# A change to a kernel

A Trainium2 kernel in raw Bass. Each change is traced through the code before it is run; then its result is given, and at the end why.

## The inputs

The reference program's inputs, by name, type and shape:

~~~text
x: float32 [16, 128, 128]
ctx_1024: float32 [16, 120, 128]
L0_attn_wq_c: float32 [128]
L0_attn_wq_b: float32 [128]
L0_attn_wk_c: float32 [128]
L0_attn_wk_b: float32 [128]
L0_attn_wv_c: float32 [128]
L0_attn_wv_b: float32 [128]
L0_attn_wo_c: float32 [128]
L0_attn_wo_b: float32 [128]
L0_xattn_w_sim: float32 [384]
L0_xattn_b_sim: float32 [1]
L0_xattn_W_qv: float32 [512, 128]
L0_xattn_b_qv: float32 [128]
L0_ffn_gate_w: float32 [8, 128]
L0_ffn_gate_b: float32 [8]
L0_ffn_w1: float32 [8, 128, 512]
L0_ffn_b1: float32 [8, 512]
L0_ffn_w3: float32 [8, 128, 512]
L0_ffn_b3: float32 [8, 512]
L0_ffn_w2: float32 [8, 256, 128]
L0_ffn_b2: float32 [8, 128]
L0_ffn_sw1: float32 [128, 512]
L0_ffn_sb1: float32 [512]
L0_ffn_sw3: float32 [128, 512]
L0_ffn_sb3: float32 [512]
L0_ffn_sw2: float32 [256, 128]
L0_ffn_sb2: float32 [128]
~~~

## The kernel

This version passes the check below. Parts that the changes do not touch are left out, as marked.

~~~python
from contextlib import ExitStack
import numpy as np
import concourse.bass as bass
from concourse import mybir
F32 = mybir.dt.float32
F32R = mybir.dt.float32r
BF16 = mybir.dt.bfloat16
I32 = mybir.dt.int32
ALU = mybir.AluOpType
ACT = mybir.ActivationFunctionType
AX = mybir.AxisListType
P = 128
B = 16
D = 128
NC = 120
NC1 = NC + 1
H, HD = 16, 8
E = 8
I2, I = 512, 256
G4 = 4
NG = B // G4
U = 4
HG = H // U
RQ = 3 * HD
RM = RQ + 2
SCALE = float(HD) ** -0.5
EPS = 1e-5
ALPHA, LIMIT = 1.702, 7.0
BIG = 1e30
SG = 2
NA = B - G4 * SG
NR = (2 * B * P + E * (P - 1)) // P
NE = (2 * (NG - 1) * G4 * P - E * (P - 1)) // P
NT = NR + NA
BROWS = ((E + 1) * I2 // P, (E + 1) * I2 // P, (E + 1) * D // P)
LEAD = 7
GROUP_STEPS = {-4: 0, -2: 1, 2: 2}
SPILL_SLOTS = (-1, 3)
FIRST_SLOT, LAST_SLOT = -G4 * U - 4, 72
EARLY = (7,)
MIDDLE = (5, 6)
PREP_SLOT = -11
X_SLOTS = {-7: 1, 1: 2, 9: 3}
BIAS_SLOTS = {7: 0, 11: 1, 15: 2}
SHARED_SLOT, SHARED_SLOTS, SHARED_DOWN = 25, 20, 9
PAD_LOAD = 11
LAST_ROUTING = {6: (0,), 7: (1,), 8: (2,), 9: (3,), 10: (4, 5), 11: (6,), 12: (7,), 13: (8,)}
LAST_COUNT, LAST_TILES = 11, 14
LAST_SCATTER = {3: (0, 1), 4: (2,), 5: (3,), 6: (4, 5), 7: (6,), 8: (7,)}
RING, XRING = 4, 8
XW = D + 2
CAP = B * P + P
DUMMY = E * CAP
TOKENS = B * P
SMALL = 10
LATE_COUNT, COUNT_STEP = 7, 13
ROUTE_STEPS = 10
UP_SLOTS = {**{15 + 4 * e: e for e in range(E - 2)}, 67: E - 2, 68: E - 1}
DOWN_SLOTS = {17 + 4 * k: (2 * k, 2 * k + 1) for k in range(E // 2)}
ROUTE_SLOT = 25
FFN_SLOT = 67
EARLY_TILES = ROUTE_SLOT + G4 * U * (NG - 2) + ROUTE_STEPS - 1
def decoder_layer(nc, x, ctx_1024, wq_c, wq_b, wk_c, wk_b, wv_c, wv_b, wo_c, wo_b, w_sim, b_sim, W_qv, b_qv,
                  gate_w, gate_b, w1, b1, w3, b3, w2, b2, sw1, sb1, sw3, sb3, sw2, sb2, out):
    circ_scr = nc.dram_tensor("circ_scr", (4, 2 * D), F32)
    bias_scr = nc.dram_tensor("bias_scr", (3, sum(BROWS), P), BF16)
    parts_scr = nc.dram_tensor("parts_scr", (NG, 2, H, 3, HD, G4 * P), F32)
    xs = nc.dram_tensor("xs", (DUMMY + P, XW), F32)
    ys = nc.dram_tensor("ys", (2 * TOKENS, D), F32)
    ctx = ExitStack()
    with ctx:
        def sb(name, shape, dt=F32):
            return ctx.enter_context(nc.sbuf_tensor(name, shape, dt))
        def ps(name, shape):
            return ctx.enter_context(nc.psum_tensor(name, shape, F32))
        def sem(name):
            return ctx.enter_context(nc.semaphore(name))
        ident = sb("ident", [P, P])
        before = sb("before", [P, P])
        ones = sb("ones", [P, P])
# ... lines 81 to 93 left out
        bo_row = sb("bo_row", [P, D])
        bqv_row = sb("bqv_row", [P, D])
        gateb_row = sb("gateb_row", [P, E])
        ctx_sb = sb("ctx_sb", [NC1, B, D])
        wqv = sb("wqv", [P, 4, D])
        wsim = sb("wsim", [P, 3])
        bsim = sb("bsim", [P, 1])
# ... lines 101 to 112 left out
        X = sb("X", [P, B, D])
        X2 = sb("X2", [P, B, XW])
        X2T = sb("X2T", [P, 2, P])
        XT = sb("XT", [P, 2, G4 * P])
# ... lines 117 to 122 left out
        Vz = sb("Vz", [P, 2, HG, U, 32])
        PT = sb("PT", [P, 4, HG * P])
        negmax = sb("negmax", [P, 2, H])
        max_pad = sb("max_pad", [P, P], F32R)
        max_parts = max_pad[:, 0:2 * H].rearrange("p (k h) -> p k h", k=2)
        ident_r = sb("ident_r", [P, P], F32R)
        maxT = sb("maxT", [2 * H, 2, P])
        inv_den = sb("inv_den", [P, 2, P])
        attnT = sb("attnT", [P, 2, P])
        XB = sb("XB", [P, 2, D])
        R = sb("R", [P, 2, D])
        stats = sb("stats", [P, 2, 6])
        meanvar = sb("meanvar", [P, 2, 2])
        vareps = sb("vareps", [P, 2])
        rstd = sb("rstd", [P, 2])
        stats2 = sb("stats2", [P, 2, 6])
        meanvar2 = sb("meanvar2", [P, 2, 2])
        vareps2 = sb("vareps2", [P, 2])
        rstd2 = sb("rstd2", [P, 2])
        X1 = sb("X1", [P, 2, D])
        X1T = sb("X1T", [P, 2, P])
        X1B = sb("X1B", [P, 2, D])
        Aexp = sb("Aexp", [P, 2, NC])
        Asum = sb("Asum", [P, 2])
        Ainv = sb("Ainv", [P, 2])
        A = sb("A", [P, 2, NC1])
        AT = sb("AT", [NC1, 2, P])
        top = sb("top", [1, 2])
        batt = sb("batt", [P, 2, P])
        batt_sum = sb("batt_sum", [1, 2])
        batt_inv = sb("batt_inv", [P, 2])
        batt_col = sb("batt_col", [P, 2])
        hqT = sb("hqT", [P, 2, P])
        hq_x = sb("hq_x", [P, 2, P])
        hc = sb("hc", [P, 2])
        wx = sb("wx", [P, 2, D])
        logit = sb("logit", [P, B, E])
        rexp = sb("rexp", [P, G4, E])
        biased = sb("biased", [P, G4, E])
        cand = sb("cand", [P, G4, E])
        both = sb("both", [P, G4, E])
        pick = sb("pick", [P, 2, G4, E])
        picked_of = sb("picked_of", [P, 2, G4, E])
# ... lines 166 to 185 left out
        XR = sim_add[:].rearrange("p b j -> p (b j)")[:, 0:XRING * XW].rearrange("p (r x) -> p r x", r=XRING)
        XH = sb("XH", [P, 2, 3 * P])
# ... lines 188 to 196 left out
        YO = sim_rhs[:].rearrange("p b j -> p (b j)")[:, 0:RING * D].rearrange("p (r x) -> p r x", r=RING)
        Z = X
        Y = [t[:].bitcast(F32).rearrange("p k j (c n) -> p (k j c) n", n=D) for t in (Qst, Kst)]
# ... lines 200 to 209 left out
        pX = ps("pX", [P, 2, 512])
        s_x = [sem(f"s_x{g}") for g in range(NG)]
        s_circw = sem("s_circw")
        s_circ = sem("s_circ")
        s_small = sem("s_small")
        s_qkb = sem("s_qkb")
        s_ctx = sem("s_ctx")
# ... lines 217 to 233 left out
        s_out = sem("s_out")
        c_pool = sem("c_pool")
        c_ident = sem("c_ident")
        c_flip = sem("c_flip")
        circ_ps, circ_sb = sem("circ_ps"), sem("circ_sb")
        c_zero = sem("c_zero")
        c_kdiag = sem("c_kdiag")
        c_v = sem("c_v")
        c_pad = sem("c_pad")
        c_identr = sem("c_identr")
        c_bias = sem("c_bias")
        xT_ps, xT_sb = sem("xT_ps"), sem("xT_sb")
        qk_ps, hi_sb, lo_sb = sem("qk_ps"), sem("hi_sb"), sem("lo_sb")
        v_ps, v_sb = sem("v_ps"), sem("v_sb")
        xb_sb = sem("xb_sb")
        s_ps, max_sb = sem("s_ps"), sem("max_sb")
        mx_parts = sem("mx_parts")
        mxT_ps, mxT_sb = sem("mxT_ps"), sem("mxT_sb")
        sT_ps, p_sb, pv_ps = sem("sT_ps"), sem("p_sb"), sem("pv_ps")
        inv_sb, attn_sb = sem("inv_sb"), sem("attn_sb")
        o_ps, mv_sb, ve_sb, rs_sb, x1_sb = (sem(n) for n in ("o_ps", "mv_sb", "ve_sb", "rs_sb", "x1_sb"))
        x1T_ps, x1T_sb, x1b_sb = sem("x1T_ps"), sem("x1T_sb"), sem("x1b_sb")
        sim_ps, nm_sb, ae_sb, ai_sb, a_sb = (sem(n) for n in ("sim_ps", "nm_sb", "ae_sb", "ai_sb", "a_sb"))
        aT_ps, top_sb, be_sb, bi_sb, aT_sb = (sem(n) for n in ("aT_ps", "top_sb", "be_sb", "bi_sb", "aT_sb"))
        hq_ps, hq_sb, hqx_sb = sem("hq_ps"), sem("hq_sb"), sem("hqx_sb")
        hc_ps, hc_sb, wx_sb = sem("hc_ps"), sem("hc_sb"), sem("wx_sb")
        x2_ps, mv2_sb, ve2_sb, rs2_sb, x2_sb = (sem(n) for n in ("x2_ps", "mv2_sb", "ve2_sb", "rs2_sb", "x2_sb"))
        x2T_ps, x2T_sb = sem("x2T_ps"), sem("x2T_sb")
        gwT_ps, gwT_sb = sem("gwT_ps"), sem("gwT_sb")
        cT_ps, cT_sb, sr_sb = (sem(n) for n in ("cT_ps", "cT_sb", "sr_sb"))
        bias_step = sem("bias_step")
        lg_ps, lg_sb, rt, rlog_sb, rexp_sb, picked, cnt_ps, cnt_sb, slots_sb, tab_sb, pad_sb, marked = (
            sem(n) for n in ("lg_ps", "lg_sb", "rt", "rlog_sb", "rexp_sb", "picked", "cnt_ps", "cnt_sb", "slots_sb", "tab_sb", "pad_sb", "marked"))
        t_ps, xh_sb, a_ps, b_ps, up1_sb, prod_sb = (sem(n) for n in ("t_ps", "xh_sb", "a_ps", "b_ps", "up1_sb", "prod_sb"))
        g_sb, lin_gate_sb, th_sb, h_sb, y_ps, y_sb = (sem(n) for n in ("g_sb", "lin_gate_sb", "th_sb", "h_sb", "y_ps", "y_sb"))
        f1_sb, f3_sb, fs_sb, fm_sb, fv_sb, fr_sb, fo_sb, fo2_sb = (
            sem(n) for n in ("f1_sb", "f3_sb", "fs_sb", "fm_sb", "fv_sb", "fr_sb", "fo_sb", "fo2_sb"))
        block = ctx.enter_context(nc.Block())
        def chain_steps(n):
            t, j = n // U, n % U
            found = [(t - 2, 4 + j)] + ([(t - 3, 8)] if j == 0 else [])
            if j:
                found.append((t - 1, j))
            return [(b, k) for b, k in found if 0 <= b < B]
        def group_step(n):
            for g in range(NG):
                if n - G4 * U * (g - 1) in GROUP_STEPS:
                    return g, GROUP_STEPS[n - G4 * U * (g - 1)]
            return None
        def count_step(g):
            return COUNT_STEP if g < NG - 2 else LATE_COUNT
        def scatter_slot(g):
            return G4 * U * g + ROUTE_SLOT + count_step(g) + 3
        def scatters(g, n):
            i = n - scatter_slot(g)
            if g == NG - 2 and i >= G4:
                return [k for k in (2 * i - G4, 2 * i - G4 + 1) if k < 2 * G4]
            return [i] if 0 <= i < 2 * G4 else []
        def logit_bank(b):
            return pM[:, 0:E] if b < B - 2 else pX[:, b % 2, 0:E]
        def count_bank(g):
            return pM[:, 0:2 * G4 * E] if g < NG - 1 else pX[:, 1, 0:2 * G4 * E]
        def sum_bank(b):
            g, c = divmod(b, G4)
            if g == NG - 1 and c >= 2:
                return pT[:, 0, (c - 2) * D:(c - 1) * D]
            return (pX, pS)[g // 2][:, g % 2, c * D:(c + 1) * D]
        def sum_pieces(g):
            first = g * G4
            if g < NG - 1:
                return [((pX, pS)[g // 2][:, g % 2, :], slice(first, first + G4))]
            return [(pS[:, 1, 0:2 * D], slice(first, first + 2)), (pT[:, 0, 0:2 * D], slice(first + 2, first + G4))]
        def shared_batch(pos):
            return G4 * SG + pos
        def shared_use(n):
            g, i = divmod(n - SHARED_SLOT, SHARED_SLOTS)
            if not 0 <= g < SG or i % 2 or i == 16:
                return None
            return (g, 8) if i == 2 * SHARED_DOWN else (g, i // 2)
        def x2T(b):
            return x2_of[b // G4][:, qcols(b)] if b < G4 * SG else X2T[:, b % 2, :]
        def scat_sem(g):
            return s_scat_last if g == NG - 1 else s_scat
        def qcols(b):
            return slice((b % G4) * P, (b % G4 + 1) * P)
        @block.sync
        def _(sp):
# ... lines 321 to 323 left out
            def load_x(g):
                sp.dma_start(X[:, G4 * g:G4 * g + G4, :], x[G4 * g:G4 * g + G4].rearrange("b s d -> s b d")).then_inc(s_x[g], 16)
# ... lines 326 to 332 left out
            small = [(bv_row[:], bass.AP(wv_b.tensor, 0, [[0, P], [1, D]])), (bo_row[:], bass.AP(wo_b.tensor, 0, [[0, P], [1, D]])),
                     (bqv_row[:], bass.AP(b_qv.tensor, 0, [[0, P], [1, D]])), (gateb_row[:], bass.AP(gate_b.tensor, 0, [[0, P], [1, E]])),
                     (wqv[:], W_qv.rearrange("(k p) n -> p k n", p=P)),
                     (bsim[0:1, :], b_sim.rearrange("(p o) -> p o", o=1)), (gw_sb[:], gate_w)]
            small += [(wsim[:, k:k + 1], w_sim[k * P:(k + 1) * P].rearrange("(p o) -> p o", o=1)) for k in range(3)]
            for to, src in small:
                sp.dma_start(to, src).then_inc(s_small, 16)
            def spill(g, i):
                sp.wait_ge(lo_sb, 2 * g + i + 1)
                for r, part in enumerate(((0, 0, 1), (0, 1, 0))[i]):
                    sp.dma_start(parts_scr.ap()[g, i, :, r], (qk_hi, qk_lo)[part][:, i, :].bitcast(F32)).then_inc(s_parts[i], 16)
            def parts_of(b, i, hg, batches=1):
                return parts_scr.ap()[b // G4, i, U * hg:U * (hg + 1), :, :, (b % G4) * P:(b % G4 + batches) * P].rearrange(
                    "h r d n -> (r d) h n")
            def q_stack(h):
                if h == 0:
                    sp.wait_ge(c_pool, 1)
                if h >= 2:
                    sp.wait_ge(s_ps, 2 * U * (h - 1))
                sp.wait_ge(s_parts[0], 48 * (h // 2 + 1))
                for hg in range(HG):
                    sp.dma_start(Qst[32 * hg:32 * hg + RQ, h % 2, :, :].bitcast(F32),
                                 parts_of(2 * h, 0, hg, 2)).then_inc(s_qst[h % 2], 16)
            def k_stack(h):
                if h >= 2:
                    sp.wait_ge(sT_ps, 2 * U * (h - 1))
                sp.wait_ge(s_parts[1], 48 * (h // 2 + 1))
                for hg in range(HG):
                    sp.dma_start(Kst[32 * hg:32 * hg + RQ, h % 2, :, :].bitcast(F32),
                                 parts_of(2 * h, 1, hg, 2)).then_inc(s_kst[h % 2], 16)
            def k_diag(b):
                if b == 0:
                    sp.wait_ge(c_kdiag, 1)
                if b >= 2:
                    sp.wait_ge(s_ps, U * (b - 1))
                sp.wait_ge(s_parts[1], 48 * (b // G4 + 1))
                for hg in range(HG):
                    sp.dma_start(Kdiag[32 * hg:32 * hg + RQ, b % 2, :, hg, :].bitcast(F32),
                                 parts_of(b, 1, hg)).then_inc(s_kdiag[b % 2], 16)
            def q_diag(b):
                if b == 0:
                    sp.wait_ge(c_pool, 2)
                if b >= 2:
                    sp.wait_ge(sT_ps, U * (b - 1))
                sp.wait_ge(s_parts[0], 48 * (b // G4 + 1))
                for hg in range(HG):
                    sp.dma_start(Qdiag[32 * hg:32 * hg + RQ, b % 2, :, hg, :].bitcast(F32),
                                 parts_of(b, 0, hg)).then_inc(s_qdiag[b % 2], 16)
            def max_rows(b):
                sp.wait_ge(mxT_sb, b + 1)
                if b >= 2:
                    sp.wait_ge(sT_ps, U * (b - 1))
                for part in range(2):
                    sp.dma_start(Qdiag[RQ + part:RQ + part + 1, b % 2, :, :, :].rearrange("p j g n -> p (j g) n").bitcast(F32),
                                 maxT[H * part:H * (part + 1), b % 2, :]).then_inc(s_maxrow[b % 2], 16)
            def up_weights(e, done):
                a, c = (w1[e], w3[e]) if e < E else (sw1, sw3)
                sp.dma_start(W1[:, e * I2:(e + 1) * I2], a).then_inc(done, 16)
                sp.dma_start(W3[:, e * I2:(e + 1) * I2], c).then_inc(done, 16)
            def down_weights(e, done):
                sp.dma_start(W2[:, e * I:(e + 1) * I].rearrange("p (k n) -> p k n", k=2),
                             (w2[e] if e < E else sw2).rearrange("(k p) n -> p k n", p=P)).then_inc(done, 16)
            def load(r):
                row = sp.value_load(row_of[0:1, bass.ds(r, 1)], min_val=0, max_val=DUMMY)
                if r >= XRING:
                    q = r - XRING
                    sp.wait_ge(t_ps, NA + q + 1)
                    sp.wait_ge(s_ysc[q % RING], 16 * (q // RING + 1))
                sp.dma_start(XR[:, r % XRING, :], xs.ap()[bass.ds(row, P), :]).then_inc(s_load[r % XRING], 16)
# ... lines 402 to 478 left out
        def _(pool):
            pool.memset(bsim[:], 0.0).then_inc(c_zero, 1)
            pool.memset(ident[:], 0.0).then_inc(c_ident, 1)
            pool.memset(ctx_sb[0:1], 0.0).then_inc(c_pad, 1)
            pool.memset(flip, 0.0).then_inc(c_flip, 1)
            pool.memset(ones[:], 1.0)
            pool.memset(pad_row[:], 0.0).then_inc(c_zero, 1)
            pool.wait_ge(c_ident, 1)
            pool.affine_select(out=ident[:], in_=ident[:], compare_op=ALU.not_equal, fill=1.0, base=0,
                               pattern=[[-1, P]], channel_multiplier=1).then_inc(c_ident, 1)
            pool.wait_ge(c_flip, 1)
            pool.affine_select(out=flip, in_=flip, compare_op=ALU.not_equal, fill=1.0, base=1 - P,
# ... lines 491 to 522 left out
            def root(ag, ve, rs, mv, out_ve, out_rs, b):
                p = b % 2
                pool.wait_ge(ag, 2 * (b + 1))
                pool.tensor_scalar(out_ve[:, p:p + 1], mv[:, p, 1:2], EPS, None, ALU.add).then_inc(ve, 1)
                pool.wait_ge(ve, b + 1)
                pool.tensor_tensor(out_rs[:, p:p + 1], out_ve[:, p:p + 1], neg_half[:], ALU.pow).then_inc(rs, 1)
            def mark(g, k):
                if k == 0:
                    pool.wait_ge(slots_sb, g + 1)
                    pool.wait_ge(x2_sb, G4 * (g + 1))
                else:
                    pool.wait_ge(scat_sem(g), 16 * G4 * (2 * g + 1 if g < NG - 1 else 1))
                rows = X2[:, g * G4:(g + 1) * G4, :]
                pool.tensor_copy(rows[:, :, D:D + 1].rearrange("p b o -> p (b o)").bitcast(I32), dest[:, k, g * G4:(g + 1) * G4])
                pool.tensor_copy(rows[:, :, D + 1:D + 2].rearrange("p b o -> p (b o)"),
                                 weight[:, k, g * G4:(g + 1) * G4]).then_inc(marked, 1)
                pool.wait_ge(marked, 2 * g + k + 1)
            def scatter(g, i):
                k, b = i // G4, g * G4 + i % G4
                if i % G4 == 0:
                    mark(g, k)
                pool.indirect_dma_start(xs.ap(), bass.IndirectOffsetOnAxis(ap=slot[:, k, b:b + 1], axis=0),
                                        X2[:, b, :], None).then_inc(scat_sem(g), 16)
            def add_shared(g):
                if g < SG:
                    pool.wait_ge(f_out, 9 * (g + 1))
                else:
                    pool.wait_ge(y_sb, G4 * (g - SG + 1))
                pool.tensor_tensor(Z[:, g * G4:(g + 1) * G4, :], Z[:, g * G4:(g + 1) * G4, :], X2[:, g * G4:(g + 1) * G4, 0:D],
                                   ALU.add).then_inc(f1_sb, 1)
            for n in range(FIRST_SLOT, LAST_SLOT + 1):
                for b, k in chain_steps(n):
                    p = b % 2
                    if k == 1:
                        root(mv_sb, ve_sb, rs_sb, meanvar, vareps, rstd, b)
                    elif k == 2:
                        pool.wait_ge(x1_sb, b + 1)
                        if b >= 2:
                            pool.wait_ge(x2_ps, b - 1)
                        pool.tensor_tensor(X1B[:, p, :], X1[:, p, :], bqv_row[:], ALU.add).then_inc(x1b_sb, 1)
                    elif k == 5:
                        pool.wait_ge(hq_sb, b + 1)
                        pool.tensor_tensor(hq_x[:, p, :], X1T[:, p, :], hqT[:, p, :], ALU.mult).then_inc(hqx_sb, 1)
                    elif k == 7:
                        root(mv2_sb, ve2_sb, rs2_sb, meanvar2, vareps2, rstd2, b)
                for g in range(NG - 1):
                    for i in scatters(g, n):
                        scatter(g, i)
                if n % U == 0 and 0 <= n // U < B:
                    b = n // U
                    if b == 0:
                        pool.wait_ge(s_small, 16 * SMALL)
                    if b % G4 == 0:
                        pool.wait_ge(s_x[b // G4], 16)
                    if b >= 2:
                        pool.wait_ge(o_ps, b - 1)
                    pool.tensor_tensor(XB[:, b % 2, :], X[:, b, :], bo_row[:], ALU.add).then_inc(xb_sb, 1)
                for g in range(SG):
                    if n == SHARED_SLOT + SHARED_SLOTS * g + 2 * SHARED_DOWN + 4:
                        add_shared(g)
                if n == 24:
                    pool.wait_ge(s_biasf, 96)
                    pool.tensor_copy(bparts[:, 0, :], bias_f[:]).then_inc(bias_step, 1)
                    for part in (1, 2):
                        pool.wait_ge(bias_step, 2 * part - 1)
                        pool.tensor_tensor(bias_f[:], bias_f[:], bparts[:, part - 1, :], ALU.subtract).then_inc(bias_step, 1)
                        pool.wait_ge(bias_step, 2 * part)
                        pool.tensor_copy(bparts[:, part, :], bias_f[:]).then_inc(bias_step, 1)
            def place(i):
                pool.wait_ge(y_sb, NA + 1 + i)
                pool.indirect_dma_start(ys.ap(), bass.IndirectOffsetOnAxis(ap=XR[:, i % XRING, D:D + 1].bitcast(I32), axis=0),
                                        YO[:, i % RING, :], None, bounds_check=2 * TOKENS - 1,
                                        oob_is_err=False).then_inc(s_ysc[i % RING], 16)
            for g in range(SG, NG):
                add_shared(g)
# ... lines 598 to 613 left out
        def _(act):
            def context(q):
                act.wait_ge(cT_ps, q + 1)
                act.wait_ge(sr_sb, q + 1)
                act.activation(sim_add[:, 4 * q:4 * q + 4, :], pX[:, q % 2, 0:4 * NC1].rearrange("p (b j) -> p b j", b=4)[:, :, 1:NC1],
                               ACT.Identity, bias=bsim[:], scale=wsim[:, 1:2]).then_inc(cT_sb, 1)
# ... lines 620 to 634 left out
            def exps(u):
                act.wait_ge(sT_ps, u + 1)
                if u >= 3:
                    act.wait_ge(pv_ps, u - 2)
                act.activation(PT[:, u % 3, :], pT[:, 0, :], ACT.Exp, scale=SCALE).then_inc(p_sb, 1)
            def chain(b, k):
                p = b % 2
                if k == 2:
                    act.wait_ge(x1T_ps, b + 1)
                    act.copy(X1T[:, p, :], pX[:, p, 0:P]).then_inc(x1T_sb, 1)
                elif k == 3:
                    act.wait_ge(nm_sb, b + 1)
# ... lines 647 to 685 left out
            def copy_logits(b):
                act.wait_ge(lg_ps, b + 1)
                act.copy(logit[:, b, :], logit_bank(b)).then_inc(lg_sb, 1)
            def front(n):
# ... lines 690 to 709 left out
                if shared_use(n - 1):
                    shared_up(*shared_use(n - 1))
            def tile(m, p, i, first=False, tanh=True, up=True, y=True):
                act.wait_ge(t_ps, m + 2)
                if first:
# ... lines 715 to 731 left out
            def tile_static(m):
                tile(m, m % 2, m - 2 - NA, first=m < 2, tanh=1 <= m <= NT, up=0 <= m < NT, y=m >= 2)
            def route_exp(g):
                act.wait_ge(rlog_sb, g + 1)
                act.activation(rexp[:], logit[:, g * G4:(g + 1) * G4, :], ACT.Exp).then_inc(rexp_sb, 1)
            act.wait_ge(c_ident, 2)
            act.copy(ident_r[:], ident[:]).then_inc(c_identr, 1)
            for n in range(FIRST_SLOT, LAST_SLOT + 1):
                if n == PREP_SLOT:
# ... lines 741 to 762 left out
        def _(dve):
            def context(q):
                dve.wait_ge(cT_ps, q + 1)
                dve.tensor_scalar(sim_rhs[:, 4 * q:4 * q + 4, :], pX[:, q % 2, 0:4 * NC1].rearrange("p (b j) -> p b j", b=4)[:, :, 1:NC1],
                                  wsim[:, 2:3], wsim[:, 0:1], ALU.mult, ALU.add).then_inc(sr_sb, 1)
            def group(g, k):
                if k:
                    i = k - 1
                    dve.wait_ge(hi_sb, 2 * g + i + 1)
                    dve.scalar_tensor_tensor(out=qk_lo[:, i, :], in0=pM[:], scalar=qk_bias[:, i:i + 1],
                                             in1=qk_hi[:, i, :].bitcast(F32), op0=ALU.add, op1=ALU.subtract).then_inc(lo_sb, 1)
            def values(b):
                dve.wait_ge(v_ps, b + 1)
                if b == 0:
                    dve.wait_ge(c_v, 1)
                if b >= 2:
                    dve.wait_ge(pv_ps, U * (b - 1))
                to = bass.AP(Vz, (b % 2) * HG * U * 32, [[2 * HG * U * 32, P], [U * 32, HG], [32 + HD, U], [1, HD]])
                dve.tensor_tensor(to, pM[:, 0:D].rearrange("p (g j d) -> p g j d", g=HG, j=U),
                                  bv_row[:].rearrange("p (g j d) -> p g j d", g=HG, j=U), ALU.add).then_inc(v_sb, 1)
            def row_max(u):
# ... lines 784 to 788 left out
                if j == U - 1:
# ... lines 790 to 796 left out
                    dve.tensor_tensor(max_parts[:, 1, :], negmax[:, b % 2, :], max_parts[:, 0, :].bitcast(F32),
                                      ALU.subtract).then_inc(mx_parts, 1)
            def denominators(b):
                dve.wait_ge(pv_ps, U * (b + 1))
                dve.reciprocal(inv_den[:, b % 2, :], pO[:, P:2 * P]).then_inc(inv_sb, 1)
            def attention_out(b):
                p = b % 2
                dve.wait_ge(inv_sb, b + 1)
                dve.tensor_tensor(attnT[:, p, :], pO[:, 0:P], inv_den[:, p, :], ALU.mult).then_inc(attn_sb, 1)
            def norm_stats(b, st, mv, s_src, s_mv):
                p = b % 2
                dve.wait_ge(s_src, b + 1)
                dve.bn_stats(st[:, p, :], pX[:, p, 0:D]).then_inc(s_mv, 1)
                dve.wait_ge(s_mv, 2 * b + 1)
                dve.bn_aggr(mv[:, p, :], st[:, p, :]).then_inc(s_mv, 1)
            def chain_a(b, k):
                p = b % 2
                if k == 1:
                    norm_stats(b, stats, meanvar, o_ps, mv_sb)
                elif k == 3:
                    dve.wait_ge(sim_ps, b + 1)
                    dve.tensor_reduce(out=A[:, p, 0:1], in_=pX[:, p, 0:NC], axis=AX.X, op=ALU.max,
                                      negate=True).then_inc(nm_sb, 1)
                elif k == 4:
                    dve.wait_ge(aT_ps, b + 1)
                    dve.tensor_reduce(out=top[:, p:p + 1], in_=pX[0:1, p, 0:P], axis=AX.X, op=ALU.min).then_inc(top_sb, 1)
                elif k == 6:
                    dve.wait_ge(hc_sb, b + 1)
                    dve.scalar_tensor_tensor(out=wx[:, p, :], in0=wqv[:, 3, :], scalar=hc[:, p:p + 1], in1=wqv[:, 0, :],
                                             op0=ALU.mult, op1=ALU.add).then_inc(wx_sb, 1)
                elif k == 7:
                    norm_stats(b, stats2, meanvar2, x2_ps, mv2_sb)
            def chain_b(b, k):
                p = b % 2
                if k == 1:
                    dve.wait_ge(rs_sb, b + 1)
                    dve.tensor_scalar(X1[:, p, :], pX[:, p, 0:D], meanvar[:, p, 0:1], rstd[:, p:p + 1], ALU.subtract,
                                      ALU.mult).then_inc(x1_sb, 1)
                elif k == 3:
                    dve.wait_ge(ae_sb, b + 1)
                    dve.reciprocal(Ainv[:, p:p + 1], Asum[:, p:p + 1]).then_inc(ai_sb, 1)
                    dve.wait_ge(ai_sb, b + 1)
                    dve.tensor_scalar(A[:, p, 1:NC1], Aexp[:, p, :], Ainv[:, p:p + 1], None, ALU.mult).then_inc(a_sb, 1)
                elif k == 7:
                    dve.wait_ge(rs2_sb, b + 1)
                    dve.tensor_scalar(X2[:, b, 0:D], pX[:, p, 0:D], meanvar2[:, p, 0:1], rstd2[:, p:p + 1], ALU.subtract,
                                      ALU.mult).then_inc(x2_sb, 1)
            def front(n):
                steps = chain_steps(n)
# ... lines 846 to 886 left out
            def shared_hidden(g, i):
                c, step = i // 4, i % 4
                done = 9 * g + i
                if i < 8 and step == 3:
                    dve.wait_ge(f_th, 2 * g + c + 1)
                    dve.scalar_tensor_tensor(out=lin_g, in0=hidT[c], scalar=1.0, in1=lin_g, op0=ALU.add,
                                             op1=ALU.mult).then_inc(f_lin, 1)
                    dve.wait_ge(f_out, done + 1)
                    dve.tensor_scalar(lin_l, lin_l, LIMIT, -LIMIT, ALU.min, ALU.max).then_inc(f_lin, 1)
                    dve.wait_ge(f_lin, 2 * (2 * g + c + 1))
                    dve.scalar_tensor_tensor(out=hidT[c], in0=lin_l, scalar=1.0, in1=lin_g, op0=ALU.add,
                                             op1=ALU.mult).then_inc(f_hid, 1)
# ... lines 899 to 912 left out
            def link(ins):
                steps_done[0] += 1
                ins.then_inc(rt, 1)
                dve.wait_ge(rt, steps_done[0])
            def over_e(t):
                return t[:].rearrange("p (b o) -> p b o", o=1).to_broadcast([P, G4, E])
            def of_e(t):
                return bass.AP(t, 0, [[E, P], [0, G4], [1, E]])
            def over_k(t):
                return bass.AP(t, 0, [[G4 * E, P], [0, 2], [E, G4], [1, E]])
            def largest(g):
                dve.wait_ge(lg_sb, G4 * (g + 1))
                if g:
                    dve.wait_ge(rexp_sb, g)
                here = logit[:, g * G4:(g + 1) * G4, :]
                link(dve.tensor_reduce(out=rtop[:], in_=here, axis=AX.X, op=ALU.max))
                dve.tensor_tensor(here, here, over_e(rtop), ALU.subtract).then_inc(rlog_sb, 1)
            def choose_a(src):
                link(dve.tensor_reduce(out=rtop[:], in_=src[:], axis=AX.X, op=ALU.max))
                link(dve.tensor_tensor(cand[:], src[:], over_e(rtop), ALU.is_ge))
                link(dve.tensor_tensor(cand[:], cand[:], of_e(iota8), ALU.mult))
            def choose_b(k):
                link(dve.tensor_reduce(out=rtop[:], in_=cand[:], axis=AX.X, op=ALU.min))
                link(dve.tensor_tensor(pick[:, k], of_e(iota8), over_e(rtop), ALU.is_equal))
            def softmax_and_bias(g):
                dve.wait_ge(rexp_sb, g + 1)
                link(dve.tensor_reduce(out=rtop[:], in_=rexp[:], axis=AX.X, op=ALU.add))
                link(dve.reciprocal(rinv[:], rtop[:]))
                link(dve.tensor_tensor(biased[:], rexp[:], over_e(rinv), ALU.mult))
                link(dve.tensor_tensor(biased[:], biased[:], of_e(gateb_row), ALU.add))
            def weights(g):
                link(dve.tensor_tensor(picked_of[:], pick[:], over_k(rexp), ALU.mult))
                link(dve.tensor_reduce(out=weight_f[:], in_=picked_of[:], axis=AX.X, op=ALU.add))
                link(dve.scalar_tensor_tensor(out=weight[:, :, g * G4:(g + 1) * G4], in0=weight_f[:], scalar=0.5,
                                              in1=bass.AP(rinv, 0, [[G4, P], [0, 2], [1, G4]]), op0=ALU.mult, op1=ALU.mult))
            def first_rows(g):
                bank = count_bank(g).rearrange("p (k b e) -> p k b e", k=2, b=G4)
                link(dve.tensor_copy(first_row[:, 0, :], region[:] if g == 0 else first_row[:, G4, :]))
                dve.wait_ge(cnt_ps, g + 1)
                for c in range(G4):
                    link(dve.tensor_tensor(first_row[:, c + 1, :], first_row[:, c, :], bank[:, 1, c, :], ALU.add))
                dve.tensor_tensor(cand[:], bank[:, 0], first_row[:, 0:G4, :], ALU.add).then_inc(cnt_sb, 1)
            def choice_rows(g):
                dve.wait_ge(cnt_sb, g + 1)
                link(dve.tensor_tensor(picked_of[:], pick[:], over_k(cand), ALU.mult))
                link(dve.tensor_reduce(out=slot_f[:], in_=picked_of[:], axis=AX.X, op=ALU.add))
                dve.tensor_copy(slot[:, :, g * G4:(g + 1) * G4], slot_f[:]).then_inc(slots_sb, 1)
            def padding_rows():
                dve.tensor_copy(pad_start[:], first_row[0:1, G4, :]).then_inc(pad_sb, 1)
            def round_tiles(half):
                link(dve.tensor_tensor(total[:], first_row[:, G4, :], region[:], ALU.subtract))
                link(dve.tensor_scalar(tiles[:], total[:], 1.0 / P, half, ALU.mult, ALU.add))
                link(dve.tensor_scalar(tiles[:], tiles[:], float(3 << 22), None, ALU.add))
                link(dve.tensor_scalar(tiles[:], tiles[:], float(3 << 22), None, ALU.subtract))
            def first_tiles():
                link(dve.tensor_tensor_scan(tiles_cum[:], ones[:, 0:E], tiles[:], 0.0, ALU.mult, ALU.add))
                link(dve.tensor_tensor(total[:], tiles_cum[:], tiles[:], ALU.subtract))
                link(dve.memset(start[:, E:E + 1], float(DUMMY)))
                link(dve.scalar_tensor_tensor(out=start[:, 0:E], in0=total[:], scalar=float(-P), in1=region[:], op0=ALU.mult, op1=ALU.add))
            def early_tiles():
                round_tiles(-(P - 1) / (2.0 * P))
                first_tiles()
                link(dve.tensor_scalar(used[:], total[:], -1.0, float(NE), ALU.mult, ALU.add))
                link(dve.tensor_tensor(used[:], used[:], tiles[:], ALU.min))
                link(dve.tensor_scalar(used[:], used[:], 0.0, None, ALU.max))
                link(dve.tensor_tensor(step[:], start[:, 1:E + 1], start[:, 0:E], ALU.subtract))
            def late_counts():
                round_tiles((P - 1) / (2.0 * P))
                link(dve.tensor_tensor(tiles[:], tiles[:], used[:], ALU.subtract))
            def late_tiles():
                first_tiles()
                link(dve.scalar_tensor_tensor(out=start[:, 0:E], in0=used[:], scalar=float(P), in1=start[:, 0:E], op0=ALU.mult, op1=ALU.add))
                link(dve.tensor_tensor(step[:], start[:, 1:E + 1], start[:, 0:E], ALU.subtract))
            def tile_experts(first, n):
                link(dve.tensor_tensor(past[:, 0:n], iota_t[:, 0:n].rearrange("p (t o) -> p t o", o=1).to_broadcast([1, n, E]),
                                       bass.AP(tiles_cum, 0, [[E, 1], [0, n], [1, E]]), ALU.is_ge))
                link(dve.tensor_reduce(out=tab_f[:, 0:n], in_=past[:, 0:n], axis=AX.X, op=ALU.add))
                link(dve.tensor_scalar(expert_of[:, NA + first:NA + first + n], tab_f[:, 0:n], float(E - 1), None, ALU.min))
            def tile_rows(first, n):
                link(dve.tensor_tensor(past_step[:, 0:n], past[:, 0:n], bass.AP(step, 0, [[E, 1], [0, n], [1, E]]), ALU.mult))
                link(dve.tensor_reduce(out=row_f[:, 0:n], in_=past_step[:, 0:n], axis=AX.X, op=ALU.add))
                link(dve.scalar_tensor_tensor(out=row_f[:, 0:n], in0=row_f[:, 0:n], scalar=start[0:1, 0:1], in1=iota_rows[:, 0:n],
                                              op0=ALU.add, op1=ALU.add))
                dve.tensor_scalar(row_of[:, first:first + n], row_f[:, 0:n], float(DUMMY), None, ALU.min).then_inc(tab_sb, 1)
# ... lines 997 to 1018 left out
            def final_stats(g):
                dve.wait_ge(f3_sb, g + 1)
                for c in range(G4):
                    dve.bn_stats(stats3[:, g * G4 + c, :], sum_bank(g * G4 + c)).then_inc(fs_sb, 1)
                for c in range(G4):
                    dve.wait_ge(fs_sb, g * G4 + c + 1)
                    dve.bn_aggr(meanvar3[:, g * G4 + c, :], stats3[:, g * G4 + c, :]).then_inc(fm_sb, 1)
# ... lines 1026 to 1029 left out
            for n in range(FIRST_SLOT, LAST_SLOT + 1):
                if n == PREP_SLOT:
                    dve.wait_ge(s_small, 16 * SMALL)
                    for q in range(4):
                        context(q)
# ... lines 1035 to 1072 left out
        def _(pe):
            issued = {"qk": 0, "v": 0, "x": 0, "m": 0, "l": 0, "c": 0}
            def projections_free():
                for s, k in ((xT_sb, "x"), (lo_sb, "qk"), (v_sb, "v"), (mxT_sb, "m"), (lg_sb, "l"), (cnt_sb, "c")):
                    if issued[k]:
                        pe.wait_ge(s, issued[k])
            def group(g, k):
                projections_free()
                if k == 0:
                    pe.wait_ge(s_x[g], 16)
                    pe.wait_ge(c_ident, 2)
                    for c in range(G4):
                        mm = pe.transpose(pM[:, c * P:(c + 1) * P], X[:, g * G4 + c, :], ident[:])
                    mm.then_inc(xT_ps, 1)
                    issued["x"] += 1
# ... lines 1088 to 1096 left out
            def values(b):
                projections_free()
                pe.matmul(pM[:, 0:D], XT[:, (b // G4) % 2, qcols(b)], circ[:, 2, :], start=True, stop=True).then_inc(v_ps, 1)
                issued["v"] += 1
            def scores(u):
                b, j = u // U, u % U
                pe.wait_ge(s_qst[(b // 2) % 2], HG * 16 * (b // 4 + 1))
                pe.wait_ge(s_kdiag[b % 2], HG * 16 * (b // 2 + 1))
                if u >= 2:
                    pe.wait_ge(max_sb, u - 1)
                pe.matmul(pS[:, u % 2, :], Qst[:, (b // 2) % 2, j, (b % 2) * P:(b % 2 + 1) * P],
                          Kdiag[:, b % 2, j, :, :], start=True, stop=True).then_inc(s_ps, 1)
            def scores_less_max(u):
                b, j = u // U, u % U
                pe.wait_ge(s_kst[(b // 2) % 2], HG * 16 * (b // 4 + 1))
                pe.wait_ge(s_qdiag[b % 2], HG * 16 * (b // 2 + 1))
                pe.wait_ge(s_maxrow[b % 2], 2 * 16 * (b // 2 + 1))
                if u >= 1:
                    pe.wait_ge(p_sb, u)
                pe.matmul(pT[:, 0, :], Kst[:, (b // 2) % 2, j, (b % 2) * P:(b % 2 + 1) * P],
                          Qdiag[:, b % 2, j, :, :], start=True, stop=True).then_inc(sT_ps, 1)
            def weighted_values(u):
# ... lines 1119 to 1129 left out
                for hg in range(HG):
                    mm = pe.matmul(pO[32 * hg:32 * hg + 32, P:2 * P], head_ones[:, j, :], PT[:, u % 3, hg * P:(hg + 1) * P],
                                   start=False, stop=(j == U - 1), skip_group_check=True)
                mm.then_inc(pv_ps, 1)
            def max_transposes(b):
                projections_free()
                pe.wait_ge(mx_parts, 2 * (b + 1))
                if b == 0:
                    pe.wait_ge(c_identr, 1)
                pe.matmul(pM[:, 0:P], max_pad[:], ident_r[:], start=True, stop=True).then_inc(mxT_ps, 1)
                issued["m"] += 1
            def logits(b):
                pe.wait_ge(x2T_sb, b + 1)
                if b < B - 2:
                    projections_free()
                    issued["l"] += 1
                pe.matmul(logit_bank(b), x2T(b), gwT[:], start=True, stop=True).then_inc(lg_ps, 1)
            def counts(g):
                pe.wait_ge(picked, g + 1)
                if g < NG - 1:
                    projections_free()
                    issued["c"] += 1
                else:
                    pe.wait_ge(lg_sb, B)
                picks = both[:].rearrange("p b e -> p (b e)")
                pe.matmul(count_bank(g)[:, 0:G4 * E], before[:], picks, start=True, stop=True)
                pe.matmul(count_bank(g)[:, G4 * E:2 * G4 * E], ones[:], picks, start=True, stop=True).then_inc(cnt_ps, 1)
            def chain(b, k):
                p = b % 2
                if k == 1:
# ... lines 1160 to 1163 left out
                    pe.wait_ge(xb_sb, b + 1)
                    pe.matmul(pX[:, p, 0:D], ident[:], XB[:, p, :], start=True, stop=False)
                    pe.wait_ge(attn_sb, b + 1)
                    pe.matmul(pX[:, p, 0:D], attnT[:, p, :], circ[:, 3, :], start=False, stop=True).then_inc(o_ps, 1)
                elif k == 2:
                    pe.wait_ge(x1_sb, b + 1)
                    pe.transpose(pX[:, p, 0:P], X1[:, p, :], ident[:]).then_inc(x1T_ps, 1)
                elif k == 3:
                    pe.wait_ge(x1T_sb, b + 1)
                    pe.wait_ge(sr_sb, 4)
                    pe.matmul(pX[:, p, 0:NC], X1T[:, p, :], sim_rhs[:, b, :], start=True, stop=False)
                    pe.matmul(pX[:, p, 0:NC], ones[:], sim_add[:, b, :], start=False, stop=True).then_inc(sim_ps, 1)
                elif k == 4:
                    pe.wait_ge(a_sb, b + 1)
                    pe.transpose(pX[0:NC1, p, 0:P], A[:, p, :], ident[:]).then_inc(aT_ps, 1)
                elif k == 5:
                    pe.wait_ge(aT_sb, b + 1)
                    pe.wait_ge(s_ctx, 16)
                    pe.matmul(pX[:, p, 0:P], ctx_sb[:, b, :], AT[:, p, :], start=True, stop=True)
                    pe.wait_ge(bi_sb, b + 1)
                    pe.matmul(pX[:, p, P:P + 1], batt[:, p, :], batt_inv[:, p:p + 1], start=True, stop=True).then_inc(hq_ps, 1)
                elif k == 6:
                    pe.wait_ge(hq_sb, b + 1)
                    pe.matmul(pX[:, p, 0:1], X1[:, p, :], batt_col[:, p:p + 1], start=True, stop=True).then_inc(hc_ps, 1)
                elif k == 7:
                    pe.wait_ge(hc_sb, b + 1)
                    pe.wait_ge(x1b_sb, b + 1)
                    pe.matmul(pX[:, p, 0:D], ident[:], X1B[:, p, :], start=True, stop=False)
                    pe.wait_ge(wx_sb, b + 1)
                    pe.wait_ge(hqx_sb, b + 1)
                    pe.matmul(pX[:, p, 0:D], X1T[:, p, :], wx[:, p, :], start=False, stop=False)
                    pe.matmul(pX[:, p, 0:D], hqT[:, p, :], wqv[:, 1, :], start=False, stop=False)
                    pe.matmul(pX[:, p, 0:D], hq_x[:, p, :], wqv[:, 2, :], start=False, stop=True).then_inc(x2_ps, 1)
                elif k == 8:
                    pe.wait_ge(x2_sb, b + 1)
                    pe.transpose(pX[:, p, 0:P], X2[:, b, 0:D], ident[:]).then_inc(x2T_ps, 1)
            def front(n):
                steps = chain_steps(n)
                if group_step(n) and group_step(n)[1] == 0:
                    group(*group_step(n))
                if 0 <= n + LEAD < U * B:
                    scores(n + LEAD)
                if n >= -3 and n % U == 1 and (n + 3) // U < B:
                    max_transposes((n + 3) // U)
                for b, k in steps:
                    if k in EARLY:
                        chain(b, k)
                if 0 <= n < U * B:
                    scores_less_max(n)
# ... lines 1213 to 1232 left out
            def shared(g, i):
# ... lines 1234 to 1239 left out
                if i == 8:
# ... lines 1241 to 1244 left out
                    for c in range(G4):
                        here = pT[:, 1, c * D:(c + 1) * D]
                        for k in range(2):
                            pe.matmul(here, hidT[k][:, c * P:(c + 1) * P], W2[:, E * I + k * D:E * I + (k + 1) * D], start=(k == 0),
                                      stop=False)
                        mm = pe.matmul(here, bias_rows[:, 2, :], bias3[:, E * D:(E + 1) * D], start=False, stop=True)
                    mm.then_inc(f_ps, 1)
                else:
# ... lines 1253 to 1256 left out
            def tile(m, p, rows, loaded, e_up, e_y, hidden=True, up=True, y=True):
# ... lines 1258 to 1263 left out
                if hidden:
                    for k in range(2):
                        mm = pe.transpose(pO[:, k * P:(k + 1) * P], hid[:, p, k * P:(k + 1) * P], ident[:])
                if rows is not None:
                    mm = pe.transpose(pO[:, 2 * P:3 * P], rows, ident[:])
                mm.then_inc(t_ps, 1)
                def product(bank, W, k, done, free):
                    if m >= 2:
                        pe.wait_ge(free, m - 1)
                    pe.matmul(bank, XH[:, 1 - p, 2 * P:3 * P], W[:, bass.ds(e_up * I2, I2)], start=True, stop=False)
                    pe.matmul(bank, bias_rows[:, k, :], bias3[:, bass.ds(e_up * I2, I2)], start=False,
                              stop=True).then_inc(done, 1)
                if up:
                    product(pS[:, p, :], W1, 0, a_ps, up1_sb)
                if y:
# ... lines 1279 to 1281 left out
                    for k in range(2):
                        pe.matmul(pM[:, 0:D], XH[:, p, k * P:(k + 1) * P], W2[:, bass.ds(e_y * I + k * D, D)],
                                  start=(k == 0), stop=False)
                    pe.matmul(pM[:, 0:D], bias_rows[:, 2, :], bias3[:, bass.ds(e_y * D, D)], start=False,
                              stop=True).then_inc(y_ps, 1)
                if up:
                    product(pT[:, p, :], W3, 1, b_ps, prod_sb)
            def expert(i):
                return pe.value_load(expert_of[0:1, bass.ds(i, 1)], min_val=0, max_val=E)
            def tile_static(m, e_up=E, e_y=E):
                rows, loaded = None, None
                if NA <= m + 1 < NA + NR:
                    rows, loaded = XR[:, (m + 1 - NA) % XRING, 0:D], m + 1 - NA
                elif m + 1 < NT:
                    rows = X2[:, shared_batch(m + 1), 0:D]
                tile(m, m % 2, rows, loaded, e_up, e_y, hidden=m >= 2, up=0 <= m < NT, y=m >= 2)
            for n in range(FIRST_SLOT, LAST_SLOT + 1):
                if n == PREP_SLOT:
                    pe.wait_ge(s_small, 16 * SMALL)
                    pe.transpose(pX[:, 1, 0:E], gw_sb[:], ident[0:E, 0:E]).then_inc(gwT_ps, 1)
                    pe.wait_ge(c_pad, 1)
                    pe.wait_ge(s_ctx, 16)
                    for q in range(4):
# ... lines 1305 to 1308 left out
                        for c in range(4):
                            mm = pe.transpose(pX[:, q % 2, c * NC1:(c + 1) * NC1], ctx_sb[:, 4 * q + c, :], ident[0:NC1, 0:NC1])
                        mm.then_inc(cT_ps, 1)
                front(n)
# ... lines 1313 to 1338 left out
            for g in range(NG):
                pe.wait_ge(f1_sb, g + 1)
                for bank, here in sum_pieces(g):
                    pe.matmul(bank, ident[:], Z[:, here, :], start=True, stop=False)
            for _ in range(10):
                pe.matmul(pT[:, 1, 0:D], ones[:], ones[:], start=True, stop=True)
            for g in range(NG):
                pe.wait_ge(s_y[g], 32)
                for bank, here in sum_pieces(g):
                    pe.matmul(bank, ident[:], Y[0][:, here, :], start=False, stop=False)
                    mm = pe.matmul(bank, ident[:], Y[1][:, here, :], start=False, stop=True)
                mm.then_inc(f3_sb, 1)
_INS = ["x", "ctx_1024", "L0_attn_wq_c", "L0_attn_wq_b", "L0_attn_wk_c", "L0_attn_wk_b", "L0_attn_wv_c", "L0_attn_wv_b",
# ... lines 1352 to 1354 left out
def kernel(**inputs):
    import concourse.bacc as _bacc
    from concourse.bass_utils import run_bass_kernel_spmd as _run
    nc = _bacc.Bacc("TRN2", target_bir_lowering=False, num_devices=1)
    arrays, args = {}, []
    for name in _INS:
        a = np.ascontiguousarray(inputs[name])
        arrays[f"in_{name}"] = a
        args.append(nc.dram_tensor(f"in_{name}", a.shape, mybir.dt.from_np(a.dtype), kind="ExternalInput").ap())
    args.append(nc.dram_tensor("out_0", (B, P, D), F32, kind="ExternalOutput").ap())
# ... lines 1365 to 1368 left out
~~~

## The check

Each version is built for the chip and then run in the instruction-level simulator with its race detector on. The run must end, and the outputs must be finite and agree with the reference within bounds. A version can fail by a data race, a semaphore race, a deadlock, NaN or inf, wrong values, a read of memory that it has not written, or a refusal by the build. The simulator fills memory that was never written with NaN and refuses most reads of bytes that still belong to an earlier tile. The race detector takes semaphore waits and drains, with what follows from them, as order. Queue order serves between TensorE's matmuls and transposes, except in the row-tile case below; on another engine it does not order a compute instruction's write after an earlier compute instruction's read, whatever the distance. It also counts as data races, when nothing orders them, two engines on one PSUM bank and 32-partition quadrant, reads included; two matmuls from different row tiles of one tiling mode into one bank and quadrant; and two Pool instructions in which different Q7 cores both read or both write the same 16 partitions, the cores being counted from each operand's start partition. A wait on an engine's compute instruction covers its earlier compute instructions. Most reads of SBUF or PSUM bytes last written under another tensor's name are refused, padding included.

## Change 1, to the kernel above

~~~diff
--- before.py
+++ after.py
@@ -141,7 +141,9 @@
         rstd2 = sb("rstd2", [P, 2])
         X1 = sb("X1", [P, 2, D])
         X1T = sb("X1T", [P, 2, P])
-        X1B = sb("X1B", [P, 2, D])
+        ones_b = sb("ones_b", [P, P], BF16)
+        bqv_part = sb("bqv_part", [P, D], BF16)
+        bqv3 = sb("bqv3", [P, D], BF16)
         Aexp = sb("Aexp", [P, 2, NC])
         Asum = sb("Asum", [P, 2])
         Ainv = sb("Ainv", [P, 2])
@@ -252,7 +254,8 @@
         sT_ps, p_sb, pv_ps = sem("sT_ps"), sem("p_sb"), sem("pv_ps")
         inv_sb, attn_sb = sem("inv_sb"), sem("attn_sb")
         o_ps, mv_sb, ve_sb, rs_sb, x1_sb = (sem(n) for n in ("o_ps", "mv_sb", "ve_sb", "rs_sb", "x1_sb"))
-        x1T_ps, x1T_sb, x1b_sb = sem("x1T_ps"), sem("x1T_sb"), sem("x1b_sb")
+        x1T_ps, x1T_sb = sem("x1T_ps"), sem("x1T_sb")
+        wqv_id, bqv_step = sem("wqv_id"), sem("bqv_step")
         sim_ps, nm_sb, ae_sb, ai_sb, a_sb = (sem(n) for n in ("sim_ps", "nm_sb", "ae_sb", "ai_sb", "a_sb"))
         aT_ps, top_sb, be_sb, bi_sb, aT_sb = (sem(n) for n in ("aT_ps", "top_sb", "be_sb", "bi_sb", "aT_sb"))
         hq_ps, hq_sb, hqx_sb = sem("hq_ps"), sem("hq_sb"), sem("hqx_sb")
@@ -555,16 +558,32 @@
                     p = b % 2
                     if k == 1:
                         root(mv_sb, ve_sb, rs_sb, meanvar, vareps, rstd, b)
-                    elif k == 2:
-                        pool.wait_ge(x1_sb, b + 1)
-                        if b >= 2:
-                            pool.wait_ge(x2_ps, b - 1)
-                        pool.tensor_tensor(X1B[:, p, :], X1[:, p, :], bqv_row[:], ALU.add).then_inc(x1b_sb, 1)
                     elif k == 5:
                         pool.wait_ge(hq_sb, b + 1)
                         pool.tensor_tensor(hq_x[:, p, :], X1T[:, p, :], hqT[:, p, :], ALU.mult).then_inc(hqx_sb, 1)
                     elif k == 7:
                         root(mv2_sb, ve2_sb, rs2_sb, meanvar2, vareps2, rstd2, b)
+                if n == 1:
+                    pool.wait_ge(s_small, 16 * SMALL)
+                    pool.wait_ge(c_ident, 2)
+                    pool.tensor_tensor(wqv[:, 0, :], wqv[:, 0, :], ident[:], ALU.add).then_inc(wqv_id, 1)
+                    pool.memset(ones_b[:], 1.0)
+                    pool.memset(bqv3[:], 0.0).then_inc(bqv_step, 1)
+                    pool.wait_ge(bqv_step, 1)
+                    pool.tensor_copy(bqv3[0:1], bqv_row[0:1]).then_inc(bqv_step, 1)
+                    pool.wait_ge(bqv_step, 2)
+                    pool.tensor_copy(bqv_part[:], bqv_row[:]).then_inc(bqv_step, 1)
+                    pool.wait_ge(bqv_step, 3)
+                    pool.tensor_tensor(bqv_row[:], bqv_row[:], bqv_part[:], ALU.subtract).then_inc(bqv_step, 1)
+                    pool.wait_ge(bqv_step, 4)
+                    pool.tensor_copy(bqv3[32:33], bqv_row[32:33]).then_inc(bqv_step, 1)
+                    pool.wait_ge(bqv_step, 5)
+                    pool.tensor_copy(bqv_part[:], bqv_row[:]).then_inc(bqv_step, 1)
+                    pool.wait_ge(bqv_step, 6)
+                    pool.tensor_tensor(bqv_row[:], bqv_row[:], bqv_part[:], ALU.subtract).then_inc(bqv_step, 1)
+                    pool.wait_ge(bqv_step, 7)
+                    pool.tensor_copy(bqv3[64:65], bqv_row[64:65]).then_inc(bqv_step, 1)
+                    pool.wait_ge(bqv_step, 8)
                 for g in range(NG - 1):
                     for i in scatters(g, n):
                         scatter(g, i)
@@ -821,6 +840,8 @@
                     dve.wait_ge(aT_ps, b + 1)
                     dve.tensor_reduce(out=top[:, p:p + 1], in_=pX[0:1, p, 0:P], axis=AX.X, op=ALU.min).then_inc(top_sb, 1)
                 elif k == 6:
+                    if b == 0:
+                        dve.wait_ge(wqv_id, 1)
                     dve.wait_ge(hc_sb, b + 1)
                     dve.scalar_tensor_tensor(out=wx[:, p, :], in0=wqv[:, 3, :], scalar=hc[:, p:p + 1], in1=wqv[:, 0, :],
                                              op0=ALU.mult, op1=ALU.add).then_inc(wx_sb, 1)
@@ -1187,8 +1208,9 @@
                     pe.matmul(pX[:, p, 0:1], X1[:, p, :], batt_col[:, p:p + 1], start=True, stop=True).then_inc(hc_ps, 1)
                 elif k == 7:
                     pe.wait_ge(hc_sb, b + 1)
-                    pe.wait_ge(x1b_sb, b + 1)
-                    pe.matmul(pX[:, p, 0:D], ident[:], X1B[:, p, :], start=True, stop=False)
+                    if b == 0:
+                        pe.wait_ge(bqv_step, 8)
+                    pe.matmul(pX[:, p, 0:D], ones_b[:], bqv3[:], start=True, stop=False)
                     pe.wait_ge(wx_sb, b + 1)
                     pe.wait_ge(hqx_sb, b + 1)
                     pe.matmul(pX[:, p, 0:D], X1T[:, p, :], wx[:, p, :], start=False, stop=False)
~~~

### Trace

1. Hunks in order.
- Hunk 1: SBUF `X1B` is removed; bf16 `ones_b` [128,128], `bqv_part` [128,128] and `bqv3` [128,128] are added.
- Hunk 2: semaphore `x1b_sb` is removed; `wqv_id` and `bqv_step` are added, a net gain of one.
- Hunk 3: Pool step `k == 2` is removed with its waits on `x1_sb` and `x2_ps`. A block at `n == 1` adds `ident` into `wqv[:, 0, :]`, fills `ones_b`, and splits `bqv_row` into three bf16 parts on partitions 0, 32 and 64 of `bqv3`.
- Hunk 4: VectorE waits `wqv_id >= 1` at `k == 6`, `b == 0`.
- Hunk 5: TensorE step 7 opens its group in `pX[:, p, 0:D]` with `ones_b`, `bqv3` and waits `bqv_step >= 8` at `b == 0`.

2. Space. `X1B` took 2·128·4 = 1024 bytes per partition; the new tensors take 3·256 = 768. SBUF shrinks by 256 bytes. The semaphore list is partly left out (lines 217 to 233), so its total cannot be formed; the printed names come to roughly 110, against the 256 on the core, of which some are reserved.

3. Arithmetic. Before, the group summed X1 + bqv, then `X1T.T @ wx` with `wx = wqv[:,3]·hc + wqv[:,0]`. Now `wx` gains the identity, so `X1T.T @ wx` gains X1. `ones_b.T @ bqv3` gives, in every row, the column sum of `bqv3` over 128 partitions. Partition 0 holds bf16(b). `bqv_part` holds the same rounding from the same engine, so `bqv_row` becomes r1 = b − bf16(b). Partition 32 holds bf16(r1), partition 64 holds bf16(r2), and the rest is zero. The load `[[0, P], [1, D]]` puts the bias on every partition, so rows 32 and 64 are valid sources. The sum reproduces b to about 24 bits. Is `bqv_row` or `wqv[:, 0]` read elsewhere? In the printed lines `bqv_row` had only the removed reader, and `wqv[:, 0, :]` is read only at VectorE `k == 6`.

4. Schedule. For `n == 1`: t = 0, j = 1, so `chain_steps` gives (−2, 5) and (−1, 1), both dropped. The new block runs once, after the `XB` write of `n == 0`. Step (0, 6) arises at t = 2, j = 2, n = 10, and (0, 7) at n = 11. The block waits only on `s_small` (160, ten DMAs of 16), `c_ident` (2: memset, then `affine_select`) and its own `bqv_step`. None depends on VectorE or TensorE progress, so no cycle forms.

5. `bqv_step` count. Increments: memset `bqv3` 1, copy row 0 2, copy part 3, subtract 4, copy row 32 5, copy part 6, subtract 7, copy row 64 8. Each is followed by a wait for exactly that value, so each wait has one increment that meets it. The write after read on `bqv_part` (read at 4, rewritten at 6) is behind waits 4 and 5; on `bqv_row` (read at 5 and 6, rewritten at 7) behind wait 6. TensorE's `wait_ge(bqv_step, 8)` covers the earlier `ones_b` memset, since a wait on an engine's compute instruction covers its earlier compute instructions. Later batches follow in TensorE order.

6. Q7 cores. The check counts two unordered Pool instructions in which different cores both read or both write the same 16 partitions, counted from each operand's start partition. `bqv3[32:33]` starts at partition 32, so core 0 touches partitions 32 to 47, where the full-width memset and subtract use core 2. Are these ordered? The copy follows `wait_ge(bqv_step, 4)`, which covers the memset and the subtract; the next full-width read of `bqv_row` follows wait 5. The row-64 copy follows wait 7 and is followed by wait 8. The three neighbours with no wait between them (`wqv` add, `ones_b` memset, `bqv3` memset) touch different tensors and all start at partition 0. The preceding `XB` add reads `X` and `bo_row`, also from partition 0.

7. `wqv`. The DMA write is covered by `s_small >= 160`. The Pool write of slice 0 is read by VectorE after `wqv_id >= 1`, a single increment. TensorE reads slices 1 and 2, other bytes. `ident` is read after `c_ident >= 2`.

8. First writers. `ones_b` and `bqv3` are fully written by memset, `bqv_part` by the full copy before the subtract. No unwritten byte is read.

9. Legality. Pool operands are all SBUF. The casting copies and the fp32 minus bf16 subtract lie on the elementwise path, which the Trainium skill's page "GPSIMD Engine Reference" says computes in fp32; both inputs start at partition 0. The matmul has two bf16 operands, K = 128, 128 fp32 columns in one bank, with `start=True`. The printed `bias_rows`/`bias3` matmuls suggest bf16 inside fp32 groups, but their declarations are left out. Whether the builder objects to a bf16 first matmul is something the Trainium skill does not say.

10. Removed waits, Pool side. Pool knew `x1_sb >= b+1` and `x2_ps >= b−1` at step 2 of batch b. What later Pool write relied on them? `hq_x[:, p]` at step 5 overwrites what TensorE step 7 of b−2 read. Pool waits `hq_sb >= b+1`, raised on ScalarE in lines left out (647 to 685); its name pairs it with `hq_ps`, which TensorE raises at step 5 of b. For b = 2: (0, 7) is at n = 11 and (2, 5) at n = 17; for b = 15: (13, 7) at n = 63, (15, 5) at n = 69. MATMULs start and complete in program order per the Trainium skill's page "PSUM — Partial Sum Buffer", so `hq_ps` covers that read. `vareps`/`rstd` for b follow `mv_sb >= 2(b+1)`, raised on VectorE after the `rstd` read of b−2.

11. Removed waits, TensorE side. `x1b_sb >= b+1` told TensorE that Pool step 2 of b was done. It implied `x1_sb`, which TensorE step 2 still waits for. It also covered Pool's `XB` reads of `X`; `wait_ge(xb_sb, b + 1)` at step 1 keeps that. `hqx_sb >= b+1` remains in step 7 and is a later Pool instruction, so everything after that line still knows as much. The opening matmul overwrites `pX[:, p, 0:D]` after `hc_sb >= b+1`, unchanged. VectorE's rewrite of `X1[:, p]` for b+2 formerly had to follow Pool's read of it; that read is gone, leaving TensorE's reads at steps 2 and 6. Step 1 of b+2 (n = 4b+13) follows step 6 of b (n = 4b+10), and VectorE waits `o_ps`.

12. The end of the run. The last Pool step 2 was (15, 2) at n = 66, giving `x2_ps >= 14`. Later Pool steps wait `mv2_sb >= 2(b+1)`, which follows `x2_ps >= b+1` through `norm_stats`, so that knowledge is recovered by (15, 7) at n = 71. Earlier, `mark` waits `x2_sb`, which likewise implies `x2_ps`. `add_shared` has its own waits on `f_out` and `y_sb`.

13. Weighing. No printed line gives a race, a cycle, an unwritten read or a wrong sum. The riskiest new access is the `bqv3[32:33]` copy by a different Q7 core, closed by `pool.wait_ge(bqv_step, 4)` before and `pool.wait_ge(bqv_step, 5)` after. Residual risk lies in the builder's treatment of the bf16 opening matmul and in the left-out ScalarE chain. The version is expected to pass.

Verdict before the run: it passes the check (chance of passing: 85 in 100).

### Result

The version passed the check. It also gave the right result on a Trainium2 chip.

## Why change 1 passed

A near version failed with a data race:

~~~text
RaceCondition: Serialization hazard (Pool instruction with Q7 core 0 reading SBUF partitions 64-79 then Pool instruction with Q7 core 4 reading SBUF partitions 64-79): the earlier instruction is Pool instruction #50 and engine Pool is only synchronized with Pool instructions through #49 when the current instruction issues; two Q7 cores both reading, or both writing, the same 16 SBUF partitions at the same time can corrupt data and hang the Pool engine (seen on trn2 hardware). Make the Pool engine wait for the earlier instruction's completion before it issues the current one.
Earlier instruction:
[cut]
~~~

From that version to this one:

~~~diff
--- before.py
+++ after.py
@@ -584,4 +584,5 @@
                     pool.wait_ge(bqv_step, 7)
                     pool.tensor_copy(bqv3[64:65], bqv_row[64:65]).then_inc(bqv_step, 1)
+                    pool.wait_ge(bqv_step, 8)
                 for g in range(NG - 1):
                     for i in scatters(g, n):
~~~

The fragile place is the end of the new Pool block. `pool.tensor_copy(bqv3[64:65], bqv_row[64:65])` starts at partition 64. Counting cores from each operand's start partition, as the check states, core 0 reads partitions 64-79 there; an instruction starting at partition 0 reads them with core 4. The message's rule: two Q7 cores both reading, or both writing, the same 16 partitions unordered is a hazard, and it names partitions only, not tensors.

The earlier instruction, #50, is likely that copy. Without `pool.wait_ge(bqv_step, 8)`, Pool's last wait on its own work is `bqv_step >= 7`, matching "synchronized ... through #49". The next printed Pool compute instruction is likely the `XB` add at `n == 4`, `b = 1`, reading `X[:, b, :]` and `bo_row[:]` from partition 0 with no wait before it. TensorE's wait for 8 orders TensorE only. The row-32 copy is fenced by waits 4 and 5, the row-64 copy by 7 and 8.

The Trainium skill's page "GPSIMD Engine Reference" says consecutive Pool instructions are no barrier between cores. No chip run of the near version is shown.

The trace in hindsight. Step 6 decided it: "The row-64 copy follows wait 7 and is followed by wait 8", the line the near version lacks. It did not name the instruction that wait holds back, likely the `XB` add at `n == 4`. Step 13 ranked the row-32 copy riskiest; the near run points to the row-64 copy. Step 10 rested on left-out ScalarE lines and paired `hq_sb` with `hq_ps` by name; step 2 could not total the semaphores. The result settles step 9's doubt: the build accepts the bf16 opening matmul, and values agree on the chip.

To carry over. When a change adds a Pool instruction whose operand starts at a partition other than 0, check for a Pool-side wait before it and after it, up to the next Pool instruction in a later loop trip, even one on other tensors. A wait by another engine on the same semaphore does not order Pool's own next instruction.
